# A change to a kernel

A Trainium2 kernel in Tile for eight cores. Each change is traced through the code before it is run; then its result is given, and at the end why.

## The inputs

From the reference program:

~~~python
kernel_name = 'mk_prb_d2_jaxref_r8_e7b4b1'
~~~

The reference program's inputs, by name, type and shape, before any split over the cores:

~~~text
L0_attn_x: bfloat16 [4, 1024, 128]
L0_attn_ln1_w: bfloat16 [128]
L0_attn_ln1_b: bfloat16 [128]
L0_attn_Wqk: bfloat16 [32, 128]
L0_attn_bqk: bfloat16 [32]
L0_attn_Wv: bfloat16 [256, 128]
L0_attn_bv: bfloat16 [256]
L0_attn_Wg: bfloat16 [256, 128]
L0_attn_bg: bfloat16 [256]
L0_attn_Wo: bfloat16 [128, 256]
L0_attn_bo: bfloat16 [128]
L0_attn_ln2_w: bfloat16 [128]
L0_attn_ln2_b: bfloat16 [128]
L0_attn_gamma: bfloat16 [4, 32]
L0_attn_beta: bfloat16 [4, 32]
L0_attn_pos_emb: bfloat16 [65]
L0_ffn_centroids: bfloat16 [64, 128]
L0_ffn_expert_biases: bfloat16 [64]
L0_ffn_Ws_up: bfloat16 [128, 64]
L0_ffn_Ws_down: bfloat16 [64, 128]
L0_ffn_W_up: bfloat16 [64, 128, 64]
L0_ffn_W_down: bfloat16 [64, 64, 128]
L1_attn_Wv: bfloat16 [128, 128]
L1_attn_bv: bfloat16 [128]
L1_attn_Wo: bfloat16 [128, 128]
L1_attn_bo: bfloat16 [128]
L1_ffn_gate_w: bfloat16 [8, 128]
L1_ffn_gate_b: bfloat16 [8]
L1_ffn_w0: bfloat16 [8, 256, 128]
L1_ffn_b0: bfloat16 [8, 256]
L1_ffn_w1: bfloat16 [8, 256, 128]
L1_ffn_b1: bfloat16 [8, 256]
L1_ffn_w2: bfloat16 [8, 128, 256]
L1_ffn_b2: bfloat16 [8, 128]
~~~

## The kernel

This version passes the check below. Parts that the changes do not touch are left out, as marked.

~~~python
from contextlib import ExitStack
import numpy as np
import ml_dtypes
from concourse import mybir, bass
from concourse.libnrt import PhysicalAddress, get_dma_mask_from_physical, logical_to_physical_core_id
BF = mybir.dt.bfloat16
HF = mybir.dt.float16
F32 = mybir.dt.float32
ACT = mybir.ActivationFunctionType
ALU = mybir.AluOpType
AX = mybir.AxisListType
EPS = 1e-5
SAFE = 60.0 * 8.0 ** 0.5
SHRINK = 2.0 ** -40
GROUP = [list(range(8))]
def input_shard_spec():
    return {
        "L0_attn_x": (("core_a", "core_b"), "hbm", None),
        "L0_ffn_W_up": (("core_a", "core_b", "hbm"), None, None),
        "L0_ffn_W_down": (("core_a", "core_b", "hbm"), None, None),
        "L1_ffn_w0": (("core_a", "core_b", "hbm"), None, None),
        "L1_ffn_w1": (("core_a", "core_b", "hbm"), None, None),
        "L1_ffn_w2": (("core_a", "core_b", "hbm"), None, None),
        "L1_attn_Wv": ("hbm", None),
        "L1_attn_bv": ("hbm",),
    }
def _consts():
    c = np.zeros((128, 128 * 3 + 127), np.float32)
    c[:, 0:128] = np.eye(128)
    for m in range(128):
        h, d = divmod(m, 32)
        c[h * 32 + (d + 16) % 32, 128 + m] = 1.0
    for m in range(128):
        c[32 * (m // 32) + 8, 256 + m] = 1.0
    for m in range(127):
        c[min(abs(m - 63), 32), 384 + m] = 1.0
    return c.astype(ml_dtypes.bfloat16)
# ... lines 38 to 51 left out
def _peer(arm, rank):
    base = arm.logical - arm.logical % 8
    phys = logical_to_physical_core_id(base + rank, arm.node_id_4, trn_type="TRN2")
    return phys, PhysicalAddress.from_phys(phys), get_dma_mask_from_physical(arm.pa.phys, phys)
def kernel(tc, ins, outs):
    nc = tc.nc
    V, S, T, P = nc.vector, nc.scalar, nc.tensor, nc.gpsimd
    sp = nc.sync
    out = outs[0]
    cst_d = nc.inline_tensor(_consts(), name="cst_tab")
    rope_d = nc.inline_tensor(_rope(), name="rope_tab")
    H2 = range(2)
    EN = mybir.EngineType
    with tc.sbuf_pool(name="per", bufs=1) as per, tc.psum_pool(name="ps", bufs=2) as ps, ExitStack() as stp, ExitStack() as st0, ExitStack() as st1, ExitStack() as st2:
        l0 = st0.enter_context(tc.sbuf_pool(name="l0", bufs=1))
        pools = {"wk": l0, "sb": l0, "px": stp.enter_context(tc.psum_pool(name="px0", bufs=2))}
        def big(name, shape=(128, 2, 512), dt=F32):
            return pools["px"].tile(list(shape), dt, name=name, tag="big", bufs=2)
        def unit(name, shape=(128, 512), dt=F32):
            return pools["px"].tile(list(shape), dt, name=name, tag="unit", bufs=2)
        def tq32(name):
            return pools["px"].tile([128, 512], F32, name=name, tag="tq", bufs=2)
        def tp32(name):
            return ps.tile([128, 512], F32, name=name, tag="tp", bufs=2)
        def tpbf(name, shape, dt=BF):
            return ps.tile(shape, dt, name=name, tag="tp", bufs=2)
        def acc(name, shape=(128, 512)):
            return ps.tile(list(shape), F32, name=name, tag="acc", bufs=2)
        def keep(name, shape, dt=BF, bufs=1):
            return per.tile(list(shape), dt, name=name, bufs=bufs)
        def sb(name, shape, dt=BF):
            return pools["sb"].tile(list(shape), dt, name=name)
        def wkt(shape, dt, name, bufs=2):
            return pools["wk"].tile(list(shape), dt, name=name, bufs=bufs)
        def after(inst, earlier):
            tc.add_manual_dep(inst.ins, earlier.ins.name, mybir.DependencyInfo(mybir.DependencyClass.NoSync, mybir.DependencyReason.DATA), reason="order")
        ev = keep("ev", [128, 2, 8, 256])
        evw = ev[:].rearrange("p s a b -> p (s a b)").bitcast(mybir.dt.uint32)
        kvr = keep("kvr", [64, 256], HF)
        xall = keep("xall", [128, 2, 512])
        mark = keep("mark", [128, 4])
        P.memset(mark[:], 0.0)
        met = [keep("met", [128, 8, 2])]
        wup = sb("wup", [128, 64, 64])
        wdn = sb("wdn", [128, 32, 128])
        wl1 = [keep("wl1%d" % k, [128, 8, 2, 128]) for k in range(3)]
        w0T, w1T, w2T = wl1
        ms = st1.enter_context(tc.manual_schedule(engines={EN.PE, EN.Activation, EN.DVE, EN.Pool, EN.SP}))
        x_sb = sb("x_sb", [128, 4, 128])
        sp.dma_start(out=x_sb[:].rearrange("p (s u) d -> p s u d", s=2), in_=ins["L0_attn_x"][0, :, :].rearrange("(s p u) d -> p s u d", s=2, u=2))
        cent = sb("cent", [64, 128])
        S.dma_start(out=cent[:], in_=ins["L0_ffn_centroids"][:, :])
        wupm = sb("wupm", [128, 8, 64])
        sp.dma_start(out=wupm[:], in_=ins["L0_ffn_W_up"][:, :, :].rearrange("e d f -> d e f"))
        eb = sb("eb", [128, 64])
        S.dma_start(out=eb[:], in_=ins["L0_ffn_expert_biases"][:].unsqueeze(0).to_broadcast([128, 64]))
        S.preload_act_table_set("silu_and_others")
        cst = keep("cst", [128, 128 * 3 + 127])
        sp.dma_start(out=cst[:], in_=cst_d[:, :])
        ident, perm, bsel = cst[:, 0:128], cst[:, 128:256], cst[:, 256:384]
        vrow = sb("vrow", [7, 128])
        S.dma_start(out=vrow[0:1, :], in_=ins["L0_attn_ln1_w"][:].unsqueeze(0))
        S.dma_start(out=vrow[1:2, :], in_=ins["L0_attn_ln1_b"][:].unsqueeze(0))
        S.dma_start(out=vrow[2:3, :], in_=ins["L0_attn_gamma"][:, :].rearrange("h d -> (h d)").unsqueeze(0))
        S.dma_start(out=vrow[3:4, :], in_=ins["L0_attn_beta"][:, :].rearrange("h d -> (h d)").unsqueeze(0))
        S.dma_start(out=vrow[4:6, :], in_=ins["L0_attn_bg"][:].rearrange("(c p) -> c p", c=2))
        S.dma_start(out=vrow[6:7, :].rearrange("p (a b) -> p a b", a=4), in_=ins["L0_attn_bqk"][:].unsqueeze(0).unsqueeze(1).to_broadcast([1, 4, 32]))
        wdnm = sb("wdnm", [128, 4, 128])
        wqkn = sb("wqkn", [32, 128])
        sp.dma_start(out=wqkn[:], in_=ins["L0_attn_Wqk"][:, :])
        wvn = sb("wvn", [128, 2, 128])
        sp.dma_start(out=wvn[:], in_=ins["L0_attn_Wv"][:, :].rearrange("(c p) d -> p c d", c=2))
        wgn = sb("wgn", [128, 2, 128])
        sp.dma_start(out=wgn[:], in_=ins["L0_attn_Wg"][:, :].rearrange("(c p) d -> p c d", c=2))
        pe_col = sb("pe_col", [33, 1])
        sp.dma_start(out=pe_col[:], in_=ins["L0_attn_pos_emb"][0:33].unsqueeze(1))
        rows = keep("rows", [128, 736])
        P.memset(rows[:].bitcast(mybir.dt.uint32), 0)
        sp.dma_start(out=rows[0:1, 32:288], in_=ins["L0_attn_bv"][:].unsqueeze(0))
        sp.dma_start(out=wdnm[:], in_=ins["L0_ffn_W_down"][:, :, :].rearrange("e f d -> (e f) d").rearrange("(k p) d -> p k d", p=128))
        rope = sb("rope", [128, 2, 512], HF)
        pid = sp.partition_id()
        sp.dma_start(out=rope[:], in_=rope_d[bass.ds((pid % 2) * 128, 128), :].rearrange("p (a n) -> p a n", a=2))
        wsu = sb("wsu", [128, 64])
        sp.dma_start(out=wsu[:], in_=ins["L0_ffn_Ws_up"][:, :])
        wsd = sb("wsd", [64, 128])
        sp.dma_start(out=wsd[:], in_=ins["L0_ffn_Ws_down"][:, :])
        won = sb("won", [128, 256])
        sp.dma_start(out=won[:], in_=ins["L0_attn_Wo"][:, :])
        sp.dma_start(out=rows[0:1, 608:736], in_=ins["L0_attn_ln2_b"][:].unsqueeze(0))
# ... lines 142 to 145 left out
        sp.dma_start(out=ld["wo1n"][:], in_=ins["L1_attn_Wo"][:, :])
        sp.dma_start(out=wn[:, 2:4, :], in_=ins["L1_ffn_w1"][0, :, :].rearrange("(c p) d -> p c d", c=2))
        sp.dma_start(out=wn[:, 0:2, :], in_=ins["L1_ffn_w0"][0, :, :].rearrange("(c p) d -> p c d", c=2))
        sp.dma_start(out=wn[:, 4:6, :], in_=ins["L1_ffn_w2"][0, :, :].rearrange("d (c p) -> d c p", c=2))
        sp.dma_start(out=ln2w[:], in_=ins["L0_attn_ln2_w"][:].unsqueeze(0).to_broadcast([128, 128]))
        sp.dma_start(out=rows[0:1, 288:416], in_=ins["L0_attn_bo"][:].unsqueeze(0))
        def late_loads():
            ld["gb1"] = keep("gb1", [128, 8])
            sp.dma_start(out=ld["gb1"][:], in_=ins["L1_ffn_gate_b"][:].unsqueeze(0).to_broadcast([128, 8]))
            ld["gwn"] = sb("gwn", [8, 128])
            sp.dma_start(out=ld["gwn"][:], in_=ins["L1_ffn_gate_w"][:, :])
            ld["b01n"] = sb("b01n", [32, 128])
            sp.dma_start(out=ld["b01n"][0:16, :], in_=ins["L1_ffn_b0"][:, :].rearrange("e (c p) -> (e c) p", c=2))
            sp.dma_start(out=ld["b01n"][16:32, :], in_=ins["L1_ffn_b1"][:, :].rearrange("e (c p) -> (e c) p", c=2))
            ld["wv1n"] = sb("wv1n", [64, 128])
            sp.dma_start(out=ld["wv1n"][:], in_=ins["L1_attn_Wv"][:, :])
            ld["b2n"] = keep("b2n", [8, 128])
            sp.dma_start(out=ld["b2n"][:], in_=ins["L1_ffn_b2"][:, :])
            ld["bvb"] = keep("bvb", [128, 64])
            sp.dma_start(out=ld["bvb"][:], in_=ins["L1_attn_bv"][:].unsqueeze(0).to_broadcast([128, 64]))
            sp.dma_start(out=rows[0:1, 416:480], in_=ins["L1_attn_bv"][:].unsqueeze(0))
            sp.dma_start(out=rows[0:1, 480:608], in_=ins["L1_attn_bo"][:].unsqueeze(0))
        warmt = sb("warmt", [128, 512])
        V.memset(warmt[:].bitcast(mybir.dt.uint32), 0)
        V.memset(evw[:, 0:1024], 0)
        P.memset(evw[:, 1024:2048], 0)
        mhalf = keep("mhalf", [128, 8], F32)
        P.memset(mhalf[:], -0.5)
        ones = keep("ones", [128, 512])
        P.memset(ones[:], 1.0)
        btab = sb("btab", [128, 128])
        P.memset(btab[:], -1e30)
        kvx = sb("kvx", [64, 256], HF)
        P.memset(kvx[:], 0.0)
        cc = st2.enter_context(tc.collective(replica_groups=GROUP, shared_outs=[kvr[:], xall[:], ev[:], wup[:], wdn[:]] + [w[:] for w in wl1] + [m[:] for m in met], sems=11))
        n_met = {}
        def meet(k, src):
            n_met[k] = spread(met[k][:], src, 9 + k)
        def meet_wait(k, dst):
            cc.wait_inc(cc.sems[9 + k], n_met[k], acquire=[met[k][:]])
            P.tensor_copy(dst[:, 0, 0:2], met[k][:, 0, :])
        def swap_send(dst, src, sem):
            for arm in tc.SwitchCoreId([EN.Pool], n=512):
                _, pa, m = _peer(arm, (arm.logical % 8) ^ 1)
                cc.remote_dma(dst, src, remote_sem=cc.sems[sem], pid=pa.pnc, routing_id=pa.rid, dma_engine_mask=m)
        def swap_wait(dst, sem):
            for arm in tc.SwitchCoreId([EN.Pool], n=512):
                _, pa, m = _peer(arm, (arm.logical % 8) ^ 1)
                cc.wait_inc(cc.sems[sem], bin(m).count("1"), acquire=[dst])
        def spread(dst, src, sem):
            return cc.remote_dma_broadcast_einops(dst, src, remote_sem=cc.sems[sem], repeat="R p f -> S p R f")
        def transp(dst, src):
            T.transpose(dst, src, (idh[:] if src.dtype == HF else ident)[0:src.shape[0], 0:src.shape[0]])
        def ln_stats(src3, name, n=4):
            st = keep("st_" + name, [128, n, 6], F32)
            mv = keep("mv_" + name, [128, n, 2], F32)
            for t in range(n):
                V.bn_stats(st[:, t, :], src3[:, t, :])
            for t in range(n):
                V.bn_aggr(mv[:, t, :], st[:, t, :])
            return mv
        def rstd_of(mv, name, n=4):
            ve = keep("ve_" + name, [128, n], F32)
            V.tensor_scalar(ve[:], mv[:, :, 1], 1.0, EPS, ALU.mult, ALU.add)
            rs = keep("rs_" + name, [128, n], F32)
            P.tensor_tensor(rs[:], ve[:], mhalf[:, 0:n], ALU.pow)
            return rs
        mv0 = ln_stats(x_sb, "l0", 4)
        rs0 = rstd_of(mv0, "l0", n=4)
        ve0b = sb("ve0b", [128, 4], F32)
        V.tensor_scalar(ve0b[:], mv0[:, :, 1], 1.0 + EPS, EPS * EPS, ALU.mult, ALU.add)
        rs0b = sb("rs0b", [128, 4], F32)
        P.tensor_tensor(rs0b[:], ve0b[:], mhalf[:, 0:4], ALU.pow)
        n_up = spread(wup[:].rearrange("p (r e) f -> p r (e f)", r=8), wupm[:].rearrange("p e f -> p (e f)"), 3)
# ... lines 220 to 223 left out
        def warm(n):
            dm = unit("dm")
            for _ in range(n):
                T.matmul(dm[:], warmt[:, 0:128], warmt[:], start=True, stop=True)
# ... lines 228 to 246 left out
        for t in range(4):
            P.tensor_scalar(xh[:, t, :], x_sb[:, t, :], mv0[:, t, 0:1], rs0b[:, t:t + 1], ALU.subtract, ALU.mult)
            if t == 1:
                cc.wait_inc(cc.sems[3], n_up, acquire=[wup[:]])
        n_dn = spread(wdn[:].rearrange("p (r e) f -> p r (e f)", r=8), wdnm[:].rearrange("p e f -> p (e f)"), 4)
        warm(3)
# ... lines 253 to 257 left out
        cw_d = [nc.dram_tensor("cw_d%d" % h, [64, 256], HF) for h in H2]
        def shared_up(h):
            psh = tp32("psh")
            T.matmul(psh[0:64, 0:256], wsu[:], xnT[:, 256 * h:256 * h + 256], start=True, stop=True)
            st["psh"] = psh
        def shared_act(h):
            st["hsh"] = wkt([64, 256], HF, "hsh")
            S.activation(st["hsh"][:], st["psh"][0:64, 0:256], ACT.Silu)
        def shared_down(h):
            hsh = st["hsh"]
            yffs[h] = acc("yff%d" % h, (128, 2, 128))
            for t in range(2):
                T.matmul(yffs[h][:, t, :], ident, x_sb[:, 2 * h + t, :], start=(t == 0), stop=False, skip_group_check=True)
                T.matmul(yffs[h][:, t, :], ones[:, 0:128], rows[:, 608:736], start=False, stop=False, skip_group_check=True)
                T.matmul(yffs[h][:, t, :], hsh[:, 128 * t:128 * t + 128], wsd[:], start=False, stop=False, skip_group_check=True)
        pus = {}
        def U(k, n=2):
            for i in ((0, 1) if n == 2 else (n,)):
                h, q = divmod(k, 8)
                pus[k, i] = unit("pu", (128, 2, 256))
                for j in H2:
                    kk = 4 * q + 2 * i + j
                    T.matmul(pus[k, i][:, j, :], wup[:, 2 * kk:2 * kk + 2, :].rearrange("p a b -> p (a b)"), xnT[:, 256 * h:256 * h + 256], start=True, stop=True)
        def H(k, n=2):
            for i in ((0, 1) if n == 2 else (n,)):
                if i == 0:
                    hss[k] = wkt([128, 4, 256], HF, "hs", bufs=9)
                S.activation(hss[k][:, 2 * i:2 * i + 2, :].rearrange("p a b -> p (a b)"), pus[k, i][:].rearrange("p a b -> p (a b)"), ACT.Silu)
        def UH(k):
            for i in H2:
                U(k, i)
                H(k, i)
        pcs = {}
        def PC(k):
            h, q = divmod(k, 8)
            for i in H2:
                pc = tq32("pc")
                for j in H2:
                    kk = 4 * q + 2 * i + j
                    T.matmul(pc[:, 256 * j:256 * j + 256], sel[:, 2 * kk:2 * kk + 2, :].rearrange("p a b -> p (a b)"), cwT[h][:], start=True, stop=True)
                pcs[k, i] = pc
        def M(k):
            hws[k] = hss[k]
            for i in H2:
                V.tensor_tensor(hws[k][:, 2 * i:2 * i + 2, :], hss[k][:, 2 * i:2 * i + 2, :], pcs[k, i][:].rearrange("p (a b) -> p a b", a=2), ALU.mult)
        def mul(k, eng):
            h, q = divmod(k, 8)
            hws[k] = hss[k]
            eng.tensor_tensor(hws[k][:], hss[k][:], cwb[h, q // 4][:, 4 * (q % 4):4 * (q % 4) + 4, :], ALU.mult)
        def down(k):
            h, q = divmod(k, 8)
            for j in range(4):
                kk = 4 * q + j
                for t in range(2):
                    T.matmul(yffs[h][:, t, :], hws[k][:, j, 128 * t:128 * t + 128], wdn[:, kk, :], start=False, stop=(kk == 31), skip_group_check=True)
        def r2(shape, dt, name):
            return [wkt(shape, dt, name) for h in H2]
        biased, th, top8, repl = r2([128, 2, 64], F32, "biased"), r2([128, 2, 64], F32, "th"), r2([128, 2, 8], F32, "top8"), r2([128, 2, 64], F32, "repl")
        msk, wsel, wsum, wrec = r2([128, 2, 64], F32, "msk"), r2([128, 2, 64], F32, "wsel"), r2([128, 2], F32, "wsum"), r2([128, 2], F32, "wrec")
# ... lines 317 to 328 left out
        toe = nc.dram_tensor("toe", [64, 127], BF)
        toe_view = toe[:, :].rearrange("a b -> (a b)")[63:63 + 64 * 126].rearrange("(i j) -> i j", j=126)[:, 0:64]
        for h in H2:
            V.tensor_tensor(biased[h][:], affs[h][:], eb[:].unsqueeze(1).to_broadcast([128, 2, 64]), ALU.add)
            S.activation(th[h][:], affs[h][:], ACT.Tanh, scale=0.5)
        U(0)
        H(0, 0)
# ... lines 336 to 352 left out
        S.activation(x1T[:].rearrange("d (s p u) -> d s u p", s=2, u=2), pxh[:].rearrange("d (s u p) -> d s u p", s=2, u=2),
                     ACT.Identity, scale=vcol[:, 0:1], bias=vcol[:, 1:2])
        S.copy(wvgT[:], pw1[:, 0:4, :])
        U(2)
# ... lines 357 to 381 left out
        pcw = ps.tile([64, 512], HF, name="pt_cw", tag="acc", bufs=2)
# ... lines 383 to 389 left out
        sp.dma_start(out=toe[:, :].unsqueeze(0), in_=vr[:].unsqueeze(1).to_broadcast([1, 64, 127]))
        def cw_load(h, q):
            cwb[h, q] = wkt([128, 16, 256], HF, "cwb", bufs=3)
            for a in H2:
                src = cw_d[h][:, :].rearrange("(k a) n -> a k n", a=2)[a:a + 1, 16 * q:16 * q + 16, :].to_broadcast([64, 16, 256])
                sp.dma_start(out=cwb[h, q][64 * a:64 * a + 64, :, :], in_=src)
# ... lines 396 to 409 left out
        def PV(i):
            pv = unit("pv", (128, 2, 256))
            for b in H2:
                T.matmul(pv[:, b, :], x1T[:, 256 * i + 128 * b:256 * i + 128 * b + 128], wvT.rearrange("p a b -> p (a b)"), start=True, stop=False)
                T.matmul(pv[:, b, :], ones[:, 0:128], rows[:, 32:288], start=False, stop=True)
            S.activation(vtok[:, 2 * i:2 * i + 2, :].rearrange("p a b -> p (a b)"), pv[:].rearrange("p a b -> p (a b)"), ACT.Silu)
        def g_hh():
            V.tensor_scalar(hh[:], qk[:], vcol[:, 2:3], vcol[:, 3:4], ALU.mult, ALU.add)
            phs = tp32("phs")
            T.matmul(phs[:], perm, hh[:], start=True, stop=True)
            P.tensor_tensor(r1[:], hh[:], rope[:, 0, :], ALU.mult)
            st["phs"] = phs
        def g_rope():
            V.tensor_tensor(r2_[:], st["phs"][:], rope[:, 1, :], ALU.mult)
            V.tensor_tensor(ra[:], r1[0:64, :], r2_[0:64, :], ALU.add)
            V.tensor_tensor(rb[:], r1[64:128, :], r2_[64:128, :], ALU.add)
        def g_gate(c):
            pg = unit("pg")
            T.matmul(pg[:], wgT[:, c, :], x1T[:], start=True, stop=True)
            S.activation(gate[:, c, :], pg[:], ACT.Silu, bias=vcol[:, 4 + c:5 + c])
        def g_quad():
            psq = tp32("psq")
            T.matmul(psq[:], ident, btab[:].unsqueeze(1).to_broadcast([128, 4, 128]), start=True, stop=False, skip_group_check=True)
            for b in range(4):
                T.matmul(psq[:, 128 * b:128 * b + 128], rb[0:32, 128 * b:128 * b + 128], ra[0:32, 128 * b:128 * b + 128], start=False, stop=True, skip_group_check=True)
            pt = tpbf("pt_lk", [128, 4, 32], HF)
            for b in range(4):
                T.transpose(pt[:, b, :], rb[32:64, 128 * b:128 * b + 128], idh[32:64, 32:64], tile_position=(32, 0))
            st["psq"], st["plk"] = psq, pt
# ... lines 439 to 441 left out
        def g_quad_act():
            S.mul(lktok[:], st["plk"][:], 1.0 / 16.0)
            S.activation(att[:], st["psq"][:].rearrange("p (a b) -> p a b", a=4), ACT.Relu)
        def g_att2():
            V.tensor_tensor(att2[:], st["psq"][:].rearrange("p (a b) -> p a b", a=4), att[:], ALU.mult)
        def g_kv():
            pkv = tp32("pkv")
            for b in range(4):
                T.matmul(pkv[32:64, 0:256], lktok[:, b, :], vtok[:, b, :], start=(b == 0), stop=(b == 3), tile_position=(0, 32))
            st["pkv"] = pkv
        def g_kvx():
            S.copy(kvx[32:64, :], st["pkv"][32:64, 0:256])
            swap_send(kvr[:], kvx[:], 0)
        def g_wo():
            pw = tpbf("pwo", [128, 2, 128])
            for c in H2:
                transp(pw[:, c, :], won[:, 128 * c:128 * c + 128])
            woT = sb("woT", [128, 2, 128])
            S.copy(woT[:], pw[:])
            st["woT"] = woT
        kvs = sb("kvs", [64, 256], HF)
        og = sb("og", [128, 2, 512], HF)
        def g_out(c):
            if c == 0:
                V.tensor_tensor(kvs[32:64, :], kvx[32:64, :], kvr[32:64, :], ALU.add)
            po = tp32("po")
            for b in range(4):
                T.matmul(po[:, 128 * b:128 * b + 128], vtok[:, b, 128 * c:128 * c + 128], att2[:, b, :], start=(b == 0), stop=False, skip_group_check=True)
            T.matmul(po[:], kvs[32:64, 128 * c:128 * c + 128], ra[32:64, :], start=False, stop=True, skip_group_check=True, tile_position=(32, 0))
            V.tensor_tensor(og[:, c, :], po[:], gate[:, c, :], ALU.mult)
        ylw = sb("ylw", [128, 4, 128], F32)
        def g_proj_a():
            woT = st["woT"]
            pyt = tp32("py")
            py = pyt[:].rearrange("p (t d) -> p t d", t=4)
            for t in range(4):
                for c in range(2):
                    T.matmul(py[:, t, :], og[:, c, 256 * (t // 2):256 * (t // 2) + 256].rearrange("e (p u) -> e u p", u=2)[:, t % 2, :], woT[:, c, :], start=(c == 0), stop=False)
                T.matmul(py[:, t, :], ones[:, 0:128], rows[:, 288:416], start=False, stop=True)
            mvy = ln_stats(py, "y")
            st["rsy"] = rstd_of(mvy, "y")
            for t in range(4):
                V.scalar_tensor_tensor(ylw[:, t, :], py[:, t, :], mvy[:, t, 0:1], ln2w[:], ALU.subtract, ALU.mult)
        x1 = keep("x1", [128, 4, 128], F32)
        xb32 = keep("xb32", [128, 4, 128], F32)
        xbT = keep("xbT", [128, 512])
        xbT32 = keep("xbT32", [128, 512], F32)
        gbc = [keep("gbc%d" % h, [128, 8, 256]) for h in H2]
        wgT8 = keep("wgT8", [128, 512])
        b2p = keep("b2p", [128, 128])
        wg_d = [nc.dram_tensor("wg_d%d" % h, [8, 256], BF) for h in H2]
        bcol = keep("bcol", [128, 32], F32)
        gwT = keep("gwT", [128, 8], F32)
        wvT1 = keep("wvT1", [128, 64])
        wvp = keep("wvp", [128, 8, 32])
        bvp = keep("bvp", [1, 8, 32])
        bvc = keep("bvc", [128, 2], F32)
        woT1 = keep("woT1", [128, 16, 128])
        vaug = keep("vaug", [128, 8, 8, 32])
        wm = [sb("wm%d" % k, [128, 2, 128]) for k in range(3)]
        n_w = {}
        def w_prep(k):
            pw = tpbf("pwl", [128, 2, 128])
            for j in H2:
                transp(pw[:, j, :], wn[:, 2 * k + j, :])
            S.copy(wm[k][:], pw[:])
            n_w[k] = spread(wl1[k][:].rearrange("p e j h -> p e (j h)"), wm[k][:].rearrange("p j h -> p (j h)"), 5 + k)
        def w_wait(k):
            cc.wait_inc(cc.sems[5 + k], n_w[k], acquire=[wl1[k][:]], block_collective=True)
        def l1_small_pe():
            st['pw2'] = pw = tpbf("pw2", [128, 8, 128])
            transp(pw[:, 0, 0:32], ld["b01n"][:])
            transp(pw[:, 1, 0:8], ld["gwn"][:])
            transp(pw[:, 2, 0:64], ld["wv1n"][:])
        def l1_small(ld):
            pw = st['pw2']
            V.tensor_copy(bcol[:], pw[:, 0, 0:32])
            V.tensor_copy(gwT[:], pw[:, 1, 0:8])
            V.tensor_copy(wvT1[:], pw[:, 2, 0:64])
        def l1_pool(ld):
            P.memset(bvp[:], 0.0)
            P.tensor_copy(bvp[:, :, 0:8], rows[0:1, 416:480].rearrange("p (h j) -> p h j", j=8))
            P.memset(wvp[:], 0.0)
            P.tensor_copy(wvp[:, :, 0:8], wvT1[:].rearrange("p (h j) -> p h j", j=8))
            P.memset(vaug[:].rearrange("p a b c -> p (a b c)").bitcast(mybir.dt.uint32), 0)
            P.memset(vaug[:, :, :, 8:9], 1.0)
        def l1_pool0(ld):
            P.memset(wgT8[:].bitcast(mybir.dt.uint32), 0)
            P.memset(b2p[:].bitcast(mybir.dt.uint32), 0)
            P.tensor_copy(b2p[0:8, :], ld["b2n"][:])
        def l1_bias():
            pbv = tp32("pbv")
            for s in H2:
                T.matmul(pbv[:, s:s + 1], bvp[:, 4 * s:4 * s + 4, :].rearrange("p a b -> p (a b)"), ones[0:1, 0:1], start=True, stop=True)
            V.tensor_copy(bvc[:], pbv[:, 0:2])
        def wo_pe(hlf):
            st["pw3", hlf] = pw = pools["px"].tile([128, 8, 128], BF, name="pw3", tag="tq", bufs=2)
            for j in range(8):
                transp(pw[:, j, :], wop[:, 8 * hlf + j, :, :].rearrange("p a b -> p (a b)"))
        def wo_cp(hlf):
            V.tensor_copy(woT1[:, 8 * hlf:8 * hlf + 8, :], st["pw3", hlf][:])
        def l1_norm_a(h):
            for t in H2:
                V.scalar_tensor_tensor(x1[:, 2 * h + t, :], ylw[:, 2 * h + t, :], st["rsy"][:, 2 * h + t:2 * h + t + 1], yffs[h][:, t, :], ALU.mult, ALU.add)
            mv1 = ln_stats(x1[:, 2 * h:2 * h + 2, :], "l1%d" % h, 2)
            st["mv1"], st["rs1"] = mv1, rstd_of(mv1, "l1%d" % h, n=2)
        def l1_norm_b(h):
            mv1, rs1 = st["mv1"], st["rs1"]
            pt = tp32("pt_xb")
            for t in H2:
                V.tensor_scalar(xb32[:, 2 * h + t, :], x1[:, 2 * h + t, :], mv1[:, t, 0:1], rs1[:, t:t + 1], ALU.subtract, ALU.mult)
                T.transpose(pt[:, 128 * t:128 * t + 128], xb32[:, 2 * h + t, :], idf[:])
            S.copy(xbT[:, 256 * h:256 * h + 256], pt[:, 0:256])
            V.tensor_copy(xbT32[:, 256 * h:256 * h + 256], pt[:, 0:256])
        def l1_router_a(h, gb1):
# ... lines 557 to 567 left out
            dt_ = keep("dt%d" % h, [128, 2, 1], F32)
            S.activation(dt_[:], df[:], ACT.Tanh, scale=0.5)
            m1 = keep("m1%d" % h, [128, 2, 8], F32)
            V.tensor_tensor(m1[:], lg[:], srt[:, :, 0:1].to_broadcast([128, 2, 8]), ALU.is_equal)
# ... lines 572 to 580 left out
        def l1_router_b(h):
            wg8 = st["wg8"]
            pt = tpbf("pt_wg", [8, 256])
            for t in H2:
                transp(pt[:, 128 * t:128 * t + 128], wg8[:, t, :])
            V.tensor_copy(wgT8[0:8, 256 * h:256 * h + 256], pt[:])
            sp.dma_start(out=wg_d[h][:, :], in_=wgT8[0:8, 256 * h:256 * h + 256])
            sp.dma_start(out=gbc[h][:], in_=wg_d[h][:, :].unsqueeze(0).to_broadcast([128, 8, 256]))
        g1s, g2s, ats, p0s = {}, {}, {}, {}
        def f_up(n):
            h, q = divmod(n, 4)
            xs = xbT[:, 256 * h:256 * h + 256]
            g1s[n] = keep("g1", [128, 4, 256], bufs=8)
            for i in H2:
                ph1 = unit("ph1", (128, 2, 256))
                for j in H2:
                    T.matmul(ph1[:, j, :], w1T[:, 2 * q + i, j, :], xs, start=True, stop=True)
                for j in H2:
                    m = 2 * i + j
                    S.activation(g1s[n][:, m, :], ph1[:, j, :], ACT.Silu, bias=bcol[:, 16 + 4 * q + m:17 + 4 * q + m])
        def f_gate(n):
            h, q = divmod(n, 4)
            g2s[n] = keep("g2", [128, 4, 256], bufs=3)
            eng = V if n == 0 else P
            eng.tensor_tensor(g2s[n][:].rearrange("p (e c) n -> p e c n", c=2), g1s[n][:].rearrange("p (e c) n -> p e c n", c=2),
                              gbc[h][:, 2 * q:2 * q + 2, :].unsqueeze(2).to_broadcast([128, 2, 2, 256]), ALU.mult)
        def f_lin(n, i):
            h, q = divmod(n, 4)
            xs = xbT[:, 256 * h:256 * h + 256]
            if i == 0:
                ats[n] = keep("at", [128, 4, 256], bufs=3)
            ph0 = tp32("ph0")
            for j in H2:
                T.matmul(ph0[:, 256 * j:256 * j + 256], w0T[:, 2 * q + i, j, :], xs, start=True, stop=True)
            for j in H2:
                m = 2 * i + j
                V.scalar_tensor_tensor(ats[n][:, m, :], ph0[:, 256 * j:256 * j + 256], bcol[:, 4 * q + m:4 * q + m + 1], g2s[n][:, m, :], ALU.add, ALU.mult)
        def f_init():
            y1 = acc("y1", (128, 4, 128))
            for t in range(4):
                T.matmul(y1[:, t, :], ones[:, 0:128], rows[:, 480:608], start=(t == 0), stop=False, skip_group_check=True)
            st["y1"] = y1
        def f_bias(h):
            for t in H2:
                T.matmul(st["y1"][:, 2 * h + t, :], wgT8[:, 256 * h + 128 * t:256 * h + 128 * t + 128], b2p[:], start=False, stop=False, skip_group_check=True)
        def f_down(n):
            h, q = divmod(n, 4)
            for j in range(4):
                for t in range(2):
                    T.matmul(st["y1"][:, 2 * h + t, :], ats[n][:, j, 128 * t:128 * t + 128], w2T[:, 2 * q + j // 2, j % 2, :],
                             start=False, stop=(q == 3 and j == 3), skip_group_check=True)
        pT = keep("pT", [128, 2, 2, 512])
        def heads(s, hf, eng):
            pp = tp32("pp")
            T.matmul(pp[:], wvp[:, 4 * s:4 * s + 4, :].rearrange("p a b -> p (a b)"), xall[:, hf, :], start=True, stop=True)
            if eng is S:
                S.activation(pT[:, s, hf, :], pp[:], ACT.Identity, bias=bvc[:, s:s + 1])
            else:
                V.tensor_scalar(pT[:, s, hf, :], pp[:], bvc[:, s:s + 1], None, ALU.add)
        def values(hf):
            pvt = tp32("pvt")
            pv4 = pvt[:, 0:256].rearrange("p (k n) -> p k n", k=4)
            for t in range(4):
                T.matmul(pv4[:, t, :], xall[:, hf, 128 * t:128 * t + 128], wvT1[:], start=True, stop=True)
            V.tensor_tensor(vaug[:, 4 * hf:4 * hf + 4, :, 0:8], pv4.rearrange("p k (h j) -> p k h j", j=8),
                            bvb[:].rearrange("p (h j) -> p h j", j=8).unsqueeze(1).to_broadcast([128, 4, 8, 8]), ALU.add)
        PC(0)
# ... lines 648 to 679 left out
        g_kvx()
        cc.wait_inc(cc.sems[4], n_dn, acquire=[wdn[:]])
        shared_down(0)
        U(7, 1)
# ... lines 684 to 735 left out
        f_up(0)
        down(14)
        l1_router_b(0)
        down(15)
        f_up(1)
        l1_pool(ld)
        l1_norm_a(1)
        f_init()
        f_up(2)
        wo_pe(0)
        wo_pe(1)
        l1_norm_b(1)
        for arm in tc.SwitchCoreId([EN.Pool], n=512):
            r = arm.logical % 8
            _, pa, m = _peer(arm, r ^ 1)
            cc.remote_dma(xall[:, r % 2, :], xbT[:], remote_sem=cc.sems[1], pid=pa.pnc, routing_id=pa.rid, dma_engine_mask=m)
            P.tensor_copy(xall[:, r % 2, :], xbT[:])
        f_up(3)
        wo_cp(0)
        wo_cp(1)
        w_wait(0)
        w_wait(2)
        f_gate(0)
        f_gate(1)
        l1_bias()
        f_bias(0)
        f_up(4)
        l1_router_a(1, gb1)
        f_up(5)
        f_lin(0, 0)
        f_lin(0, 1)
        f_gate(2)
        swap_wait(xall[:], 1)
        P.tensor_copy(mark[:, 0:2], xall[:, 0, 0:2])
        meet(0, mark[:, 0:2])
        f_up(6)
        heads(0, 0, V)
        l1_router_b(1)
        f_lin(1, 0)
        heads(0, 1, V)
        f_up(7)
        f_down(0)
        f_gate(3)
        values(0)
        values(1)
        f_lin(1, 1)
        f_bias(1)
        f_gate(4)
        base = keep("base", [128, 4, 128], F32)
        def f_done():
            f_down(7)
            V.tensor_tensor(base[:], st["y1"][:], x1[:], ALU.add)
        pre = S.preload_act_table_set("natural_log_exp_and_others")
        st0.close()
        stp.close()
        pools["px"] = stp.enter_context(tc.psum_pool(name="px1", bufs=2, reuse_waits="tile"))
        l1 = st0.enter_context(tc.sbuf_pool(name="l1", bufs=1, reuse_waits="tile"))
        pools["sb"] = pools["wk"] = l1
        chunks = [[(0, 1, 4)], [(1, 2, 4)], [(2, 3, 4)], [(3, 4, 4)], [(0, 5, 3), (6, 7, 1)], [(1, 6, 2), (5, 6, 2)], [(2, 7, 1), (4, 5, 3)],
                  [(k, k, 1) for k in range(4)], [(k, k, 1) for k in range(4, 8)]]
        GE = (EN.PE, EN.Activation, EN.DVE, EN.Pool, EN.SP)
        sc_inv = 1.0 / float(np.sqrt(8.0))
        onrm = sb("onrm", [128, 2, 2, 16, 2, 2, 8])
        Es = [sb("E%d" % s, [128, 9, 4, 512]) for s in range(2)]
        where = {}
        for ci, ch in enumerate(chunks):
            off = 0
            for (i, j0, n) in ch:
                for jj in range(n):
                    where[(i, j0 + jj)] = (ci, off + 128 * jj)
                off += 128 * n
        def scores(step, u):
            s, ci = step
            pTs = pT[:, s, :, :].rearrange("p a b -> p (a b)")
            sc = big("sc")
            off = 0
            for (i, j0, n) in chunks[ci]:
                for g in (2 * u, 2 * u + 1):
                    T.matmul(sc[:, g % 2, off:off + 128 * n], pTs[32 * g:32 * g + 32, 128 * i:128 * i + 128],
                             pTs[32 * g:32 * g + 32, 128 * j0:128 * (j0 + n)], start=True, stop=True, tile_position=(32 * g, 0),
                             skip_group_check=True)
                off += 128 * n
            S.activation(Es[s][:, ci, 2 * u:2 * u + 2, :], sc[:], ACT.Exp, scale=sc_inv)
            if ci < 7:
                flip(s, ci, u)
        avs, begun = {}, set()
        def av_mm(s, bank, g, col, n, lhsT, rhs, last):
            if s not in avs:
                avs[s] = [acc("av0"), acc("av1")]
            first = (s, bank, g) not in begun
            begun.add((s, bank, g))
            T.matmul(avs[s][bank][32 * g:32 * g + 32, col:col + n], lhsT, rhs, start=first, stop=last, tile_position=(0, 32 * g), skip_group_check=True)
        def av_direct(s, ci):
            off = 0
            for (i, j0, n) in chunks[ci]:
                j = j0
                while j < j0 + n:
                    je = min(j0 + n, 4 if j < 4 else 8)
                    o = off + 128 * (j - j0)
                    for g in range(4):
                        av_mm(s, j // 4, g, 128 * (j % 4), 128 * (je - j), vaug[:, i, 4 * s + g, :], Es[s][:, ci, g, o:o + 128 * (je - j)], i == j0 and i in (3, 7))
                    j = je
                off += 128 * n
        flips = {}
        def flip(s, ci, u):
            ET = flips[s, ci, u] = wkt([128, 8, 128], BF, "ET", bufs=8)
            if (s, ci, u) == (0, 0, 0):
                meet_wait(0, ET)
            sp.dma_start_transpose(out=ET[:], in_=Es[s][:, ci, 2 * u:2 * u + 2, :].rearrange("p a b -> p (a b)"))
            if (s, ci, u) == (1, 6, 1):
                n_met[1] = cc.remote_sem_update_broadcast(cc.sems[10], release=[ET[:]]).ins.remote_sem_inc()
        def av_flip(s, ci):
            k = 0
            for (i, j0, n) in chunks[ci]:
                for j in range(j0, j0 + n):
                    for g in range(4):
                        av_mm(s, i // 4, g, 128 * (i % 4), 128, vaug[:, j, 4 * s + g, :], flips[s, ci, g // 2][:, 4 * (g % 2) + k, :], False)
                    k += 1
        osbs = {}
        rcs = {}
        def norm_a(s, hf, mode):
            osbs[s, hf] = wkt([128, 512], BF, "osb", bufs=4)
            cuts = {"v": [(V, 0, 512)], "s": [(S, 0, 512)], "vs": [(V, 0, 256), (S, 256, 512)]}[mode]
            for eng, lo, hi in cuts:
                if eng is V:
                    V.tensor_scalar(osbs[s, hf][:, lo:hi], avs[s][hf][:, lo:hi], SHRINK, None, ALU.mult)
                else:
                    S.mul(osbs[s, hf][:, lo:hi], avs[s][hf][:, lo:hi], SHRINK)
        def norm1(s, hf, parts=1, pool=None):
            osb = osbs[s, hf][:]
            pss = (pool or tp32)("pss")
            lns = wkt([128, 512], F32, "lns", bufs=1)
            rc = rcs[s, hf] = wkt([128, 512], BF, "rc")
            w = 512 // parts
            for k in range(parts):
                T.matmul(pss[:, w * k:w * k + w], bsel, osb[:, w * k:w * k + w], start=True, stop=True, skip_group_check=True)
            for k in range(parts):
                S.activation(lns[:, w * k:w * k + w], pss[:, w * k:w * k + w], ACT.Ln)
                S.activation(rc[:, w * k:w * k + w], lns[:, w * k:w * k + w], ACT.Exp, scale=-1.0)
        def norm2(s, hf):
            osb, rc = osbs[s, hf][:], rcs[s, hf]
            for s2 in range(2):
                V.tensor_tensor(onrm[:, s, :, :, hf, s2, :].rearrange("p u x y -> p u y x"),
                                osb[:, 256 * s2:256 * s2 + 256].rearrange("p (u y x) -> p u y x", u=2, y=8),
                                rc[:, 256 * s2:256 * s2 + 256].rearrange("p (u y x) -> p u y x", u=2, y=8), ALU.mult)
        flag = {}
        def guard_a():
            flag["sq"] = wkt([128, 64, 8], F32, "sq", bufs=1)
            va = vaug[:].rearrange("p k h j -> p (k h) j")[:, :, 0:8]
            P.tensor_tensor(flag["sq"][:], va, va, ALU.mult)
        def guard_b():
            n2 = wkt([128, 64], F32, "n2", bufs=1)
            V.reduce_sum(n2[:], flag["sq"][:], AX.X)
            flag["nm"] = wkt([128, 1], F32, "nm", bufs=1)
            V.reduce_max(flag["nm"][:], n2[:], AX.X)
        def guard_c():
            flag["pm"] = tp32("pm")
            T.transpose(flag["pm"][0:1, 0:128], flag["nm"][:], idf[:])
        def guard_d():
            gm = wkt([1, 1], F32, "gm", bufs=1)
            V.reduce_max(gm[:], flag["pm"][0:1, 0:128], AX.X)
            flag["gi"] = wkt([1, 1], mybir.dt.int32, "gi", bufs=1)
            V.tensor_scalar(flag["gi"][:], gm[:], SAFE, None, ALU.is_gt)
        def guard_e():
            flag["v"] = nc.values_load(flag["gi"][0:1, 0:1], engines=GE, min_val=0, max_val=1)
        def exact_attention(s):
            osf = wkt([128, 1024], BF, "osf", bufs=1)
            with tc.For_i(0, 1024, 128) as q0:
                pTs = pT[:, s, :, :].rearrange("p a b -> p (a b)")
                qt = wkt([128, 128], BF, "qt")
                V.tensor_copy(qt[:], pTs[:, bass.ds(q0, 128)])
                avx = tp32("avx")
                for g in range(4):
                    sc = big("scx")
                    for k in range(2):
                        T.matmul(sc[:, k, :], qt[32 * g:32 * g + 32, :], pTs[32 * g:32 * g + 32, 512 * k:512 * k + 512],
                                 start=True, stop=True, tile_position=(32 * g, 0), skip_group_check=True)
                    scf = sc[:].rearrange("p a b -> p (a b)")
                    mx = wkt([128, 1], F32, "mx")
                    V.reduce_max(mx[:], scf, AX.X)
                    V.tensor_scalar(mx[:], mx[:], -sc_inv, None, ALU.mult)
                    Ex = wkt([128, 1024], BF, "Ex", bufs=1)
                    S.activation(Ex[:], scf, ACT.Exp, scale=sc_inv, bias=mx[:])
                    px = tpbf("px", [128, 8, 128])
                    for k in range(8):
                        transp(px[:, k, :], Ex[:, 128 * k:128 * k + 128])
                    Ext = wkt([128, 8, 128], BF, "Ext", bufs=1)
                    V.tensor_copy(Ext[:], px[:])
                    for k in range(8):
                        T.matmul(avx[32 * g:32 * g + 32, 0:128], vaug[:, k, 4 * s + g, :], Ext[:, k, :], start=(k == 0), stop=(k == 7),
                                 tile_position=(0, 32 * g), skip_group_check=True)
                V.tensor_copy(osf[:, bass.ds(q0, 128)], avx[:, 0:128])
            for hf in range(2):
                osbs[s, hf] = osf[:, 512 * hf:512 * hf + 512]
                norm1(s, hf)
                norm2(s, hf)
        yT = sb("yT", [128, 2, 2, 4, 32])
        fin = sb("fin", [128, 2, 2, 128])
        def guarded(done):
            with tc.If(flag["v"] != 0):
                for s in range(2):
                    exact_attention(s)
                    wo_all(s)
                    pf = finish_psum(s)
                    V.tensor_tensor(x1[:, 2 * s:2 * s + 2, :], pf[:], x1[:, 2 * s:2 * s + 2, :], ALU.add)
                V.memset(woT1[:].bitcast(mybir.dt.uint32), 0)
                V.memset(pT[:].bitcast(mybir.dt.uint32), 0)
                P.memset(Es[0][:, 0:done], 1.0)
        def wo_mm(s, g, dst):
            onv = onrm[:, s].rearrange("p u (v x) a b c -> p u v x (a b c)", v=2)
            return [lambda qi=qi: T.matmul(dst, woT1[32 * g:32 * g + 8, qi, :], onv[32 * g:32 * g + 8, qi % 2, :, qi // 2, :], start=(qi == 0), stop=(qi == 15),
                                           tile_position=(32 * g, 0), skip_group_check=True) for qi in range(16)]
        def interleave(*lists):
            for fs in zip(*lists):
                for f in fs:
                    f()
        def wo_all(s):
            pw_ = [big("pwo0"), big("pwo1")]
            interleave(*[wo_mm(s, g, pw_[g // 2][:, g % 2, 0:64]) for g in range(4)])
            for k in range(2):
                dst = yT[:, s, :, 2 * k:2 * k + 2, :].rearrange("e v g w -> e g v w")
                src = pw_[k][:, :, 0:64].rearrange("e g (v w) -> e g v w", v=2)
                if k == 0:
                    S.copy(dst, src)
                else:
                    V.tensor_copy(dst, src)
        def finish_psum(s):
            pf = tpbf("pf", [128, 2, 128])
            for v in range(2):
                transp(pf[:, v, :], yT[:, s, v, :, :].rearrange("e g w -> e (g w)"))
            return pf
        def finish_half(s):
            pf = finish_psum(s)
            V.tensor_tensor(fin[:, s, :, :], pf[:], base[:, 2 * s:2 * s + 2, :], ALU.add)
        def send(s, sem):
            if s == 0:
                cc.wait_inc(cc.sems[10], n_met[1], block_collective=True)
            for arm in tc.SwitchCoreId([mybir.EngineType.Pool], n=512):
                r = arm.logical % 8
                _, pa, m = _peer(arm, 0)
                cc.remote_dma(ev[:, s, r, :], fin[:, s, :, :].rearrange("p a b -> p (a b)"), remote_sem=cc.sems[sem], pid=pa.pnc, routing_id=pa.rid, dma_engine_mask=m)
                if r == 0:
                    tot = 0
                    for q in range(8):
                        src, _, _ = _peer(arm, q)
                        tot += bin(get_dma_mask_from_physical(src, arm.pa.phys)).count("1")
                    cc.wait_inc(cc.sems[sem], tot, acquire=[ev[:, s]])
        def store(s):
            sp.dma_start(out=out[:, :, :].rearrange("b (c s p u) d -> s p (b c) (u d)", c=2, s=2, u=2)[s], in_=ev[:, s, :, :])
        def warm2(k):
            dm = big("dm")
            for _ in range(k):
                T.matmul(dm[:, 0, :], ident, xall[:, 0, :], start=True, stop=True)
        steps = [(s, ci) for s in range(2) for ci in range(9)]
        def av(n):
            return [lambda: av_direct(*steps[n])]
        def af(n):
            return [lambda: av_flip(*steps[n])]
        def lin(n, i):
            return [lambda: f_lin(n, i)]
        def dn(n):
            return [lambda: f_down(n)]
        def gt(n):
            return [lambda: f_gate(n)]
        plan = {
            (0, 0): lin(2, 0) + [guard_a], (0, 1): lin(2, 1) + dn(1) + gt(5),
            (1, 0): lin(3, 0) + [guard_b], (1, 1): lin(3, 1) + dn(2) + gt(6),
            (2, 0): lin(4, 0) + [guard_c, lambda: heads(1, 0, V), guard_d], (2, 1): lin(4, 1) + dn(3) + gt(7),
            (3, 0): lin(5, 0) + [lambda: heads(1, 1, V), guard_e], (3, 1): lin(5, 1) + dn(4) + [lambda: guarded(4)],
            (4, 0): lin(6, 0), (4, 1): lin(6, 1) + dn(5),
            (5, 0): lin(7, 0), (5, 1): lin(7, 1) + dn(6),
            (6, 0): [f_done], (6, 1): av(0) + af(0),
            (7, 0): av(1), (7, 1): af(1), (8, 0): av(2), (8, 1): af(2), (9, 0): av(3), (9, 1): af(3),
            (10, 0): av(4), (10, 1): af(4), (11, 0): av(5), (11, 1): af(5),
            (12, 0): av(6) + av(7), (12, 1): af(6),
            (13, 0): av(8) + [lambda: norm_a(0, 0, "v"), lambda: norm_a(0, 1, "v")],
            (14, 0): [lambda: norm1(0, 0, 1, acc), lambda: norm1(0, 1, 1, acc)], (14, 1): [lambda: norm2(0, 0), lambda: norm2(0, 1)],
            (15, 0): av(9) + af(9), (15, 1): av(10) + af(10), (16, 0): av(11) + af(11), (16, 1): av(12) + af(12), (17, 0): av(13) + af(13),
            (17, 1): av(14) + af(14) + av(15) + af(15) + av(16) + [lambda: norm_a(1, 0, "v"), lambda: norm1(1, 0)],
            (18, 0): av(17) + [lambda: norm_a(1, 1, "vs"), lambda: wo_all(0), lambda: norm1(1, 1, 2), lambda: norm2(1, 0), lambda: finish_half(0),
                               lambda: send(0, 2), lambda: norm2(1, 1), lambda: warm2(3)],
        }
        for n in range(19):
            for u in range(2):
                if n < 18:
                    scores(steps[n], u)
                for f in plan.get((n, u), ()):
                    f()
        wo_all(1)
        finish_half(1)
        send(1, 8)
        st1.close()
        st2.close()
        store(0)
        store(1)
~~~

## The check

Each version is built for the chip and then run in the instruction-level simulator with its race detector on. The run must end, and the outputs must be finite and agree with the reference within bounds. A version can fail by a data race, a semaphore race, a deadlock, NaN or inf, wrong values, a read of memory that it has not written, or a refusal by the build. The simulator fills memory that was never written with NaN and refuses most reads of bytes that still belong to an earlier tile. Tile gives a tile its slot at its first write; tiles of one tag take their slots in the order in which the code first writes them, while other ready work may be reordered; a deadlock over slots is found when the kernel is built.

## Change 1, to the kernel above

~~~diff
--- before.py
+++ after.py
@@ -91,7 +91,7 @@
         xall = keep("xall", [128, 2, 512])
         mark = keep("mark", [128, 4])
         P.memset(mark[:], 0.0)
-        met = [keep("met", [128, 8, 2])]
+        met = [keep("met", [128, 8, 4])]
         wup = sb("wup", [128, 64, 64])
         wdn = sb("wdn", [128, 32, 128])
         wl1 = [keep("wl1%d" % k, [128, 8, 2, 128]) for k in range(3)]
@@ -183,7 +183,7 @@
             n_met[k] = spread(met[k][:], src, 9 + k)
         def meet_wait(k, dst):
             cc.wait_inc(cc.sems[9 + k], n_met[k], acquire=[met[k][:]])
-            P.tensor_copy(dst[:, 0, 0:2], met[k][:, 0, :])
+            P.tensor_copy(dst[:, 0, 0:4], met[k][:, 0, :])
         def swap_send(dst, src, sem):
             for arm in tc.SwitchCoreId([EN.Pool], n=512):
                 _, pa, m = _peer(arm, (arm.logical % 8) ^ 1)
@@ -507,7 +507,7 @@
             S.copy(wm[k][:], pw[:])
             n_w[k] = spread(wl1[k][:].rearrange("p e j h -> p e (j h)"), wm[k][:].rearrange("p j h -> p (j h)"), 5 + k)
         def w_wait(k):
-            cc.wait_inc(cc.sems[5 + k], n_w[k], acquire=[wl1[k][:]], block_collective=True)
+            cc.wait_inc(cc.sems[5 + k], n_w[k], acquire=[wl1[k][:]])
         def l1_small_pe():
             st['pw2'] = pw = tpbf("pw2", [128, 8, 128])
             transp(pw[:, 0, 0:32], ld["b01n"][:])
@@ -766,8 +766,6 @@
         f_lin(0, 1)
         f_gate(2)
         swap_wait(xall[:], 1)
-        P.tensor_copy(mark[:, 0:2], xall[:, 0, 0:2])
-        meet(0, mark[:, 0:2])
         f_up(6)
         heads(0, 0, V)
         l1_router_b(1)
@@ -780,6 +778,10 @@
         values(1)
         f_lin(1, 1)
         f_bias(1)
+        for k in range(3):
+            P.tensor_copy(mark[:, k:k + 1], wl1[k][:, 0, 0, 0:1])
+        P.tensor_copy(mark[:, 3:4], xall[:, 0, 0:1])
+        meet(0, mark[:])
         f_gate(4)
         base = keep("base", [128, 4, 128], F32)
         def f_done():
@@ -796,7 +798,7 @@
         GE = (EN.PE, EN.Activation, EN.DVE, EN.Pool, EN.SP)
         sc_inv = 1.0 / float(np.sqrt(8.0))
         onrm = sb("onrm", [128, 2, 2, 16, 2, 2, 8])
-        Es = [sb("E%d" % s, [128, 9, 4, 512]) for s in range(2)]
+        Es = {}
         where = {}
         for ci, ch in enumerate(chunks):
             off = 0
@@ -808,6 +810,8 @@
             s, ci = step
             pTs = pT[:, s, :, :].rearrange("p a b -> p (a b)")
             sc = big("sc")
+            if u == 0:
+                Es[s, ci] = wkt([128, 4, 512], BF, "E", bufs=14)
             off = 0
             for (i, j0, n) in chunks[ci]:
                 for g in (2 * u, 2 * u + 1):
@@ -815,9 +819,9 @@
                              pTs[32 * g:32 * g + 32, 128 * j0:128 * (j0 + n)], start=True, stop=True, tile_position=(32 * g, 0),
                              skip_group_check=True)
                 off += 128 * n
-            S.activation(Es[s][:, ci, 2 * u:2 * u + 2, :], sc[:], ACT.Exp, scale=sc_inv)
-            if ci < 7:
-                flip(s, ci, u)
+            S.activation(Es[s, ci][:, 2 * u:2 * u + 2, :], sc[:], ACT.Exp, scale=sc_inv)
+            if ci < 7 and u == 1:
+                flip(s, ci)
         avs, begun = {}, set()
         def av_mm(s, bank, g, col, n, lhsT, rhs, last):
             if s not in avs:
@@ -833,23 +837,23 @@
                     je = min(j0 + n, 4 if j < 4 else 8)
                     o = off + 128 * (j - j0)
                     for g in range(4):
-                        av_mm(s, j // 4, g, 128 * (j % 4), 128 * (je - j), vaug[:, i, 4 * s + g, :], Es[s][:, ci, g, o:o + 128 * (je - j)], i == j0 and i in (3, 7))
+                        av_mm(s, j // 4, g, 128 * (j % 4), 128 * (je - j), vaug[:, i, 4 * s + g, :], Es[s, ci][:, g, o:o + 128 * (je - j)], i == j0 and i in (3, 7))
                     j = je
                 off += 128 * n
         flips = {}
-        def flip(s, ci, u):
-            ET = flips[s, ci, u] = wkt([128, 8, 128], BF, "ET", bufs=8)
-            if (s, ci, u) == (0, 0, 0):
+        def flip(s, ci):
+            ET = flips[s, ci] = wkt([128, 16, 128], BF, "ET", bufs=6)
+            if (s, ci) == (0, 0):
                 meet_wait(0, ET)
-            sp.dma_start_transpose(out=ET[:], in_=Es[s][:, ci, 2 * u:2 * u + 2, :].rearrange("p a b -> p (a b)"))
-            if (s, ci, u) == (1, 6, 1):
+            sp.dma_start_transpose(out=ET[:], in_=Es[s, ci][:].rearrange("p a b -> p (a b)"))
+            if (s, ci) == (1, 6):
                 n_met[1] = cc.remote_sem_update_broadcast(cc.sems[10], release=[ET[:]]).ins.remote_sem_inc()
         def av_flip(s, ci):
             k = 0
             for (i, j0, n) in chunks[ci]:
                 for j in range(j0, j0 + n):
                     for g in range(4):
-                        av_mm(s, i // 4, g, 128 * (i % 4), 128, vaug[:, j, 4 * s + g, :], flips[s, ci, g // 2][:, 4 * (g % 2) + k, :], False)
+                        av_mm(s, i // 4, g, 128 * (i % 4), 128, vaug[:, j, 4 * s + g, :], flips[s, ci][:, 4 * g + k, :], False)
                     k += 1
         osbs = {}
         rcs = {}
@@ -931,7 +935,7 @@
                 norm2(s, hf)
         yT = sb("yT", [128, 2, 2, 4, 32])
         fin = sb("fin", [128, 2, 2, 128])
-        def guarded(done):
+        def guarded():
             with tc.If(flag["v"] != 0):
                 for s in range(2):
                     exact_attention(s)
@@ -940,7 +944,8 @@
                     V.tensor_tensor(x1[:, 2 * s:2 * s + 2, :], pf[:], x1[:, 2 * s:2 * s + 2, :], ALU.add)
                 V.memset(woT1[:].bitcast(mybir.dt.uint32), 0)
                 V.memset(pT[:].bitcast(mybir.dt.uint32), 0)
-                P.memset(Es[0][:, 0:done], 1.0)
+                for t in list(Es.values()) + list(flips.values()):
+                    P.memset(t[:], 1.0)
         def wo_mm(s, g, dst):
             onv = onrm[:, s].rearrange("p u (v x) a b c -> p u v x (a b c)", v=2)
             return [lambda qi=qi: T.matmul(dst, woT1[32 * g:32 * g + 8, qi, :], onv[32 * g:32 * g + 8, qi % 2, :, qi // 2, :], start=(qi == 0), stop=(qi == 15),
@@ -998,13 +1003,13 @@
         def gt(n):
             return [lambda: f_gate(n)]
         plan = {
-            (0, 0): lin(2, 0) + [guard_a], (0, 1): lin(2, 1) + dn(1) + gt(5),
-            (1, 0): lin(3, 0) + [guard_b], (1, 1): lin(3, 1) + dn(2) + gt(6),
-            (2, 0): lin(4, 0) + [guard_c, lambda: heads(1, 0, V), guard_d], (2, 1): lin(4, 1) + dn(3) + gt(7),
-            (3, 0): lin(5, 0) + [lambda: heads(1, 1, V), guard_e], (3, 1): lin(5, 1) + dn(4) + [lambda: guarded(4)],
-            (4, 0): lin(6, 0), (4, 1): lin(6, 1) + dn(5),
-            (5, 0): lin(7, 0), (5, 1): lin(7, 1) + dn(6),
-            (6, 0): [f_done], (6, 1): av(0) + af(0),
+            (0, 0): lin(2, 0), (0, 1): lin(2, 1) + dn(1) + gt(5),
+            (1, 0): lin(3, 0), (1, 1): lin(3, 1) + dn(2) + gt(6),
+            (2, 0): lin(4, 0) + [lambda: heads(1, 0, V)], (2, 1): lin(4, 1) + dn(3) + gt(7),
+            (3, 0): lin(5, 0) + [lambda: heads(1, 1, V), guard_a], (3, 1): lin(5, 1) + dn(4),
+            (4, 0): lin(6, 0) + [guard_b], (4, 1): lin(6, 1) + dn(5) + [guard_c, guard_d],
+            (5, 0): lin(7, 0) + [guard_e], (5, 1): lin(7, 1) + dn(6),
+            (6, 0): [f_done], (6, 1): [guarded] + av(0) + af(0),
             (7, 0): av(1), (7, 1): af(1), (8, 0): av(2), (8, 1): af(2), (9, 0): av(3), (9, 1): af(3),
             (10, 0): av(4), (10, 1): af(4), (11, 0): av(5), (11, 1): af(5),
             (12, 0): av(6) + av(7), (12, 1): af(6),
~~~

### Trace

1. The diff, in order.
- `met` grows from [128, 8, 2] to [128, 8, 4]. `meet_wait` copies four columns instead of two into `dst`.
- `w_wait` drops `block_collective=True` (sems 5 to 7, `wl1`).
- The `mark` copy and `meet(0, ...)` move from just after `swap_wait(xall[:], 1)` to after `f_bias(1)`. `mark` now takes one column from each `wl1[k]` and one from `xall` (sem 9).
- `Es` changes from two whole tiles to a dict of [128, 4, 512] tiles, tag "E", 14 slots.
- `flip` runs once per step at `u == 1`. ET becomes [128, 16, 128] with 6 slots instead of [128, 8, 128] with 8.
- `av_direct` and `av_flip` are re-indexed.
- `guarded` loses `done`. Its memset now covers every tile in `Es` and `flips`.
- `plan` delays guard_a to guard_e, and `guarded` moves from (3, 1) to (6, 1).

2. The `met` shapes. `spread` uses "R p f -> S p R f", so a source of [128, 4] needs a destination of [128, 8, 4]; `meet(0, mark[:])` and the new `met` agree. `met[k][:, 0, :]` is [128, 4], and `dst[:, 0, 0:4]` of an ET of [128, 16, 128] is [128, 4]. All four `mark` columns are written: k = 0, 1, 2 by the loop and column 3 from `xall`. The shapes close.

3. Does the removed `block_collective` leave the meeting without its meaning? The meeting must say that this core has received its remote writes before transposes begin; the Trainium skill's page on debugging hangs says a crossbar transpose overlapping remote writes can hang the DMA rings. Now `P.tensor_copy(mark[:, k:k + 1], wl1[k][:, 0, 0, 0:1])` reads bytes that each `w_wait` acquires, and the spread reads `mark`, so the send follows by data. `w_wait(0)` and `w_wait(2)` are printed above it. The wait for k = 1 is not printed; `f_up(0)` reads `w1T` earlier, so it presumably lies in the omitted lines. `xall` is acquired by `swap_wait(xall[:], 1)`. No fault shows in the printed lines.

4. The transpose and its indices. The input `Es[s, ci][:]` flattens to [128, 2048], where column 512g + 128k + x holds head g and block k. A 128-wide block number is therefore 4g + k, matching `flips[s, ci][:, 4 * g + k, :]`, maximum 15. Each element of the old form, half `g // 2` and index `4 * (g % 2) + k`, maps to the same block. Both Exp halves, u = 0 and u = 1, are written before the flip at u = 1. The indices close.

5. E slots. One E tile is 4 * 512 * 2 = 4096 bytes per partition, and 14 take 56 KiB against 72 KiB before. ET takes 6 * 4 KiB = 24 KiB against 8 * 2 KiB = 16 KiB. The sum falls by 8 KiB. E number 14 (step 14) takes the slot of step 0, whose last readers are `av(0)` at (6, 1) and its flip; steps 15, 16 and 17 take those of steps 1, 2 and 3, last read by (9, 0). No later reader of these four old tiles remains; the memset in `guarded` is traced at (6, 1) and sees only E tiles 0 to 6. Slots for E close.

6. ET slots, by hand. Flips occur at u = 1 of steps 0 to 6, then 9 to 15. ET0 to ET5 are first written at steps 0 to 5 and fill all six slots. The seventh, ET6, is made by `scores(steps[6], 1)`, and its first write is `sp.dma_start_transpose(out=ET[:], ...)`. It needs the slot of ET0. Who releases ET0? Its readers are the matmuls of `av_flip(0, 0)`, that is `af(0)`, which the loop emits only after `scores`, in the list at (6, 1).

7. Without anything between, is that a cycle? SP would wait at the transpose for ET0, while PE goes on to `af(0)`, which needs ET0 only. The earlier version relied on the same lookahead: its ninth ET, at step 4 u = 0, waited for `af(0)` at (6, 1), and nothing tied PE to SP in between. So lookahead alone need not close a cycle.

8. What now lies between? The list is `[guarded] + av(0) + af(0)`. `guarded` opens `tc.If(flag["v"] != 0)` and inside runs `for t in list(Es.values()) + list(flips.values()): P.memset(t[:], 1.0)`. When it is traced, `scores(steps[6], 1)` has already put (0, 6) into `flips`, so `flips` holds seven tiles, ET0 to ET6, in a tag of six slots.

9. Can all seven be live there? The If writes ET0, and `af(0)` reads ET0 after the If, so ET0 keeps its slot through the If. The If also writes ET6, whose first write is the transpose before it. That transpose needs a slot from ET0 to ET5; all six are written in the If and read after it by `af(0)` to `af(5)`. The chain is: transpose of ET6 waits for release of ET0; the release follows `af(0)`; `af(0)` follows the If's write of ET0; the If, a discrete unit that nothing outside may interleave with, contains the write of ET6, which follows the transpose. This is a closed cycle.

10. Does it depend on the flag? No. Slots and releases are settled when the kernel is built, and both accesses sit in the traced If whether or not it is taken. The old form at (3, 1) had exactly eight ETs in eight slots and its memset touched only `Es[0][:, 0:done]`, so it had neither part of the cycle.

11. The count again: plan entries run after `scores` for the same (n, u), by `scores(steps[n], u)` and then `for f in plan.get((n, u), ())`. With `ci < 7 and u == 1`, steps 0 to 6 all flip, giving seven. The first tile is not read before (6, 1), since no `af` stands earlier in `plan`. The count stands.

12. The remaining places. `f_done` at (6, 0) forms `base` from `x1`, and `guarded` at (6, 1) then adds the exact attention to `x1`. On the taken path that addition no longer reaches `base`, so the result would lose it. This matters only when the flag is 1. The guard chain itself stays in order: guard_a at (3, 0), guard_b at (4, 0), guard_c and guard_d at (4, 1), guard_e at (5, 0). `guard_c` and `guard_d` use one "tp" bank between other matmuls and release it promptly.

13. Ranking. The slot cycle of steps 6 to 9 is met first, when the schedule is built, and holds on every schedule and for any input. The order of `base` against `x1` comes second and needs a taken branch. Everything else closed. The forecast is a deadlock over the ET slots: seven live tiles, six slots, with the If between the seventh write and the first release.

Verdict before the run: it deadlocks (chance of passing: 4 in 100).

### Result

The version deadlocked.

~~~text
concourse.bass_interp.DeadlockException: Deadlock detected!
Tile ET_3980 (needed by I-3981, InstDmaTransposeAnt from kernel.py::848) is waiting for a slot of tag 'ET' (without tag= or offset=, a tile's tag is its name) of pool 'l1' (bufs=6); all of that tag's slots are held by ET_3745, ET_3779, ET_3814, ET_3851, ET_3889, ET_3943.
If the tiles on a line above must be live at the same time, raise bufs= for their tag or give some of them another tag.
Core 0, ins I-3982, BassTileConditionalBlock from kernel.py::939 deadlocked waiting for instruction I-3981, InstDmaTransposeAnt from kernel.py::848 to complete in instruction I-3982
Core 0, ins I-4427, InstMatmult from kernel.py::831 deadlocked waiting for instruction I-4411, InstMemset from kernel.py::948 to complete in instruction I-4427
Core 0, ins I-4427, InstMatmult from kernel.py::831 deadlocked waiting for instruction I-3982, BassTileConditionalBlock from kernel.py::939 to start in instruction I-4427
Core 0, ins I-4428, InstMatmult from kernel.py::831 deadlocked waiting for instruction I-4411, InstMemset from kernel.py::948 to complete in instruction I-4428
Core 0, ins I-4428, InstMatmult from kernel.py::831 deadlocked waiting for instruction I-4427, InstMatmult from kernel.py::831 to start in instruction I-4428
Core 0, ins I-4429, InstMatmult from kernel.py::831 deadlocked waiting for instruction I-4427, InstMatmult from kernel.py::831 to start in instruction I-4429
Core 0, ins I-4430, InstMatmult from kernel.py::831 deadlocked waiting for instruct
~~~

## Trying a fix

Step 9 found it. ET_3980 is its seventh tile, the six holders from ET_3745 to ET_3943 are ET0 to ET5, I-3982 is the If, I-4411 a memset inside and I-4427 the `av_mm` matmul; the message is cut. `guarded` must precede the seventh flip; (5, 1) also cures step 12.

~~~diff
--- before.py
+++ after.py
@@ -1009,6 +1009,6 @@
             (3, 0): lin(5, 0) + [lambda: heads(1, 1, V), guard_a], (3, 1): lin(5, 1) + dn(4),
             (4, 0): lin(6, 0) + [guard_b], (4, 1): lin(6, 1) + dn(5) + [guard_c, guard_d],
-            (5, 0): lin(7, 0) + [guard_e], (5, 1): lin(7, 1) + dn(6),
-            (6, 0): [f_done], (6, 1): [guarded] + av(0) + af(0),
+            (5, 0): lin(7, 0) + [guard_e], (5, 1): lin(7, 1) + dn(6) + [guarded],
+            (6, 0): [f_done], (6, 1): av(0) + af(0),
             (7, 0): av(1), (7, 1): af(1), (8, 0): av(2), (8, 1): af(2), (9, 0): av(3), (9, 1): af(3),
             (10, 0): av(4), (10, 1): af(4), (11, 0): av(5), (11, 1): af(5),
~~~

At (5, 1) `flips` holds six tiles for six slots, so the If needs no release. ET6 then waits only for `af(0)`; each later flip finds its slot's readers emitted earlier. `guard_e` stays ahead of the If, and `f_done` now forms `base` after the x1 additions. No buffer grows. The remaining risk is a fault hidden by the deadlock, chiefly in the collective waits without `block_collective` or in omitted lines. Chance of passing: 85 in 100.

The patched version passed the check.

The run confirms that the ET cycle is gone; the patched version was not run on a chip. It cures the fault but gives up part of the guard's delay: the If moves from (6, 1) back to (5, 1). "must precede the seventh flip" is too strong: the message also allows raising `bufs=`. Putting `base` after the `x1` additions follows from code order; the pass proves it only if the flag was 1.

## Why change 1 failed

The rule comes from the code and the message: tiles live at the same time in one tag must not exceed its `bufs`, and a tile written inside a conditional and read after it is live across it. Before the change the If stood at (3, 1) and its `P.memset` covered `Es[0]` alone, so it wrote no ET tile. It still had to wait for the flips of steps 0 to 3, which read the bytes that it overwrites, but their eight ET tiles had eight slots, so none of them waited for a release.

On a chip. The build stops while the instructions are being ordered, so no program exists and nothing reaches a chip.

The trace in hindsight. Steps 8 and 9 decided it, and both hold. The message confirms the slot wait, the conditional's wait for the transpose and a matmul's wait for the conditional; that the first release follows `af(0)` comes from the code. Recounted: seven flips before the list at (6, 1), six before the one at (5, 1); E falls from 72 to 56 KiB, ET rises from 16 to 24 KiB, and the block index is at most 15.

Step 3 rested partly on left-out lines: the wait for k = 1 is not printed. The patched version keeps that code and passes, which supports it.

Step 12's second fault, `base` formed before `guarded` changes `x1`, is a real ordering fault of the failing version on the taken path. The patched version puts `guarded` at (5, 1), before `f_done` at (6, 0), so `base` takes in the additions. The loss needs the flag at 1, which the check likely does not reach.

To carry over. When a conditional block writes, or has to wait for, tiles of a rotating tag that are made before it, count the tiles of that tag that are made before the block and whose last reads or writes stand in it or after it, and compare the count with `bufs`.
